# A change to a kernel

A Trainium2 kernel in Tile for eight cores. Each change is traced through the code before it is run; then its result is given, and at the end why.

## The inputs

From the reference program:

~~~python
kernel_name = 'mk_sandwich_d1_jaxref_r4_d6cbc8'
~~~

The reference program's inputs, by name, type and shape, before any split over the cores:

~~~text
L0_attn_x: bfloat16 [4, 1024, 256]
L0_attn_W_in: bfloat16 [512, 256]
L0_attn_conv_w: bfloat16 [256, 3]
L0_attn_W_x: bfloat16 [96, 256]
L0_attn_W_dt: bfloat16 [256, 64]
L0_attn_b_dt: bfloat16 [256]
L0_attn_A_log: bfloat16 [256, 16]
L0_attn_D_param: bfloat16 [256]
L0_attn_W_C: bfloat16 [256, 16]
L0_attn_W_out: bfloat16 [256, 256]
L0_ffn_gate_w: bfloat16 [8, 256]
L0_ffn_W1: bfloat16 [8, 256, 1024]
L0_ffn_b1: bfloat16 [8, 1024]
L0_ffn_W2: bfloat16 [8, 1024, 256]
L0_ffn_b2: bfloat16 [8, 256]
L0_ffn_sW1: bfloat16 [256, 1024]
L0_ffn_sb1: bfloat16 [1024]
L0_ffn_sW2: bfloat16 [1024, 256]
L0_ffn_sb2: bfloat16 [256]
~~~

## The kernel

This version passes the check below.

~~~python
from concourse import mybir
import concourse.bass as bass
from concourse.replica_groups import get_hbm_peer, logical_to_physical_core_id
from concourse.kernels.custom_comms.operand import get_peer_info
from concourse.libnrt import PhysicalAddress
F32 = mybir.dt.float32
BF = mybir.dt.bfloat16
ALU = mybir.AluOpType
AF = mybir.ActivationFunctionType
POOL = mybir.EngineType.Pool
ENG = mybir.EngineType
T, D, N, R, H, F, E = 1024, 256, 16, 64, 256, 1024, 8
L = 512
NCH = T // L
HL = L // 2
TB = HL // 128
KS = 3
C = 96
EPS = 1e-5
DTEPS = 1e-5
def input_shard_spec():
    return {
        "L0_attn_x": (("core_a", "core_b"), None, None),
        "L0_attn_W_dt": ("hbm", None),
        "L0_attn_b_dt": ("hbm",),
        "L0_attn_A_log": ("hbm", None),
        "L0_attn_D_param": ("hbm",),
        "L0_attn_W_C": ("hbm", None),
    }
def rank_pa(arm, r):
    base = arm.logical - arm.logical % 8
    phys = logical_to_physical_core_id(base + r, arm.node_id_4)
    return PhysicalAddress.from_phys(phys % 128, node_id=arm.node_id_4)
def kernel(tc, ins, outs):
    nc = tc.nc
    from contextlib import ExitStack
    with ExitStack() as ctx:
        _body(ctx, tc, nc, ins, outs)
def _body(ctx, tc, nc, ins, outs):
    I = lambda n: ins["L0_attn_" + n]
    G = lambda n: ins["L0_ffn_" + n]
    V, S, P_, PE = nc.vector, nc.scalar, nc.gpsimd, nc.tensor
    cst = ctx.enter_context(tc.sbuf_pool(name="cst", bufs=1))
    drm = ctx.enter_context(tc.tile_pool(name="drm", bufs=1, space=bass.MemoryType.DRAM))
    wk = ctx.enter_context(tc.sbuf_pool(name="wk", bufs=2))
    ps = ctx.enter_context(tc.psum_pool(name="ps", bufs=1))
    def psum(tag, shape, dt=F32):
        return ps.tile(shape, dt, name=tag, tag=tag, bufs={"w": 4, "bx": 2, "ss": 1, "acc": 1}[tag])
    spid = nc.sync.partition_id()
    sh = spid % 2
    x = I("x")[0]
    xt = wk.tile([128, 8, D], BF, name="xt", tag="p4", bufs=4)
    xv = x.rearrange("(j p) d -> p j d", p=128)
    nc.sync.dma_start(out=xt[:, 0:3], in_=xv[:, 0:3])
    nc.scalar.dma_start(out=xt[:, 3:5], in_=xv[:, 3:5])
    win = cst.tile([128, 4, D], BF, name="win")
    Win = I("W_in")
    cw = cst.tile([128, 2, 3], BF, name="cw")
    wxd = cst.tile([64, D], BF, name="wxd")
    wxb = cst.tile([16, D], BF, name="wxb")
    wxc = cst.tile([16, D], BF, name="wxc")
    wdt = cst.tile([128, R], BF, name="wdt")
    wc = cst.tile([128, N], BF, name="wc")
    vec = cst.tile([128, 2], BF, name="vec")
    alog = cst.tile([128, N], BF, name="alog")
    gw = cst.tile([8, H], BF, name="gw")
    nc.sync.dma_start(out=cw[:], in_=I("conv_w").rearrange("(k p) j -> p k j", p=128))
    nc.scalar.dma_start(out=win[:], in_=Win.rearrange("(k p) d -> p k d", p=128))
    wout = cst.tile([128, 2, D], BF, name="wout")
    nc.scalar.dma_start(out=wout[:], in_=I("W_out").rearrange("(k p) d -> p k d", p=128))
    nc.scalar.dma_start(out=alog[:], in_=I("A_log")[:, :])
    nc.sync.dma_start(out=wdt[:], in_=I("W_dt")[:, :])
    nc.sync.dma_start(out=wc[:], in_=I("W_C")[:, :])
    nc.sync.dma_start(out=wxd[:], in_=I("W_x")[0:64, :])
    nc.scalar.dma_start(out=wxb[:], in_=I("W_x")[64:80, :])
    nc.sync.dma_start(out=wxc[:], in_=I("W_x")[80:96, :])
    nc.sync.dma_start(out=xt[:, 5:8], in_=xv[:, 5:8])
    nc.sync.dma_start(out=gw[:], in_=G("gate_w")[:, :])
    with nc.allow_non_contiguous_dma(reason="per-partition vectors"):
        nc.sync.dma_start(out=vec[:, 0:1], in_=I("b_dt")[:].rearrange("(p o) -> p o", o=1))
        nc.sync.dma_start(out=vec[:, 1:2], in_=I("D_param")[:].rearrange("(p o) -> p o", o=1))
    xres = cst.tile([128, NCH, TB, D], BF, name="xres")
    for c in range(NCH):
        nc.sync.dma_start(
            out=xres[:, c],
            in_=x[bass.ds(sh * HL + c * L, HL), :].rearrange("(j p) d -> p j d", p=128))
    yr = cst.tile([128, NCH, HL], BF, name="yr")
    b1 = cst.tile([8, E, 128], BF, name="b1")
    nc.sync.dma_start(out=b1[:], in_=G("b1").rearrange("e (k f) -> k e f", k=8))
    sb1 = cst.tile([8, 128], BF, name="sb1")
    nc.sync.dma_start(out=sb1[:], in_=G("sb1").rearrange("(k f) -> k f", k=8))
    b2 = cst.tile([8, H], BF, name="b2")
    nc.sync.dma_start(out=b2[0:8], in_=G("b2")[:, :])
    sb2 = cst.tile([1, H], BF, name="sb2")
    nc.sync.dma_start(out=sb2[:], in_=G("sb2").rearrange("(o f) -> o f", o=1))
    sw1 = cst.tile([128, 2, F], BF, name="sw1")
    nc.sync.dma_start(out=sw1[:], in_=G("sW1").rearrange("(k p) f -> p k f", p=128))
    sw2 = cst.tile([128, 8, H], BF, name="sw2")
    nc.sync.dma_start(out=sw2[:], in_=G("sW2").rearrange("(k p) f -> p k f", p=128))
    wpd = drm.tile([NCH, 2 * E, HL], BF, name="wpd")
    big = drm.tile([NCH, 128, 8, TB, D], BF, name="big")
    w1 = cst.tile([128, E, 2, F], BF, name="w1")
    w2 = cst.tile([128, E, 8, H], BF, name="w2")
    def load_experts(es, after=None):
        for e in es:
            for dst, src in ((w1[:, e], G("W1")[e].rearrange("(k p) f -> p k f", p=128)),
                             (w2[:, e], G("W2")[e].rearrange("(k p) f -> p k f", p=128))):
                d = nc.sync.dma_start(out=dst, in_=src)
                if after is not None:
                    tc.add_manual_dep(d.ins, after.ins.name,
                                      mybir.DependencyInfo(mybir.DependencyClass.Sync, mybir.DependencyReason.DATA),
                                      reason="keeps the queues free for the exchange")
    load_experts(range(4))
    ident = cst.tile([128, 128], BF, name="ident")
    xnT = wk.tile([128, 2, T + 2], BF, name="xnT", tag="xnT", bufs=1)
    mhalf = cst.tile([128, 8], F32, name="mhalf")
    cmx = cst.tile([1, NCH], mybir.dt.int32, name="cmx")
    one1 = cst.tile([128, 1], F32, name="one1")
    zr = cst.tile([1, 128], BF, name="zr")
    tri = cst.tile([128, 128], BF, name="tri")
    ones = cst.tile([128, 128], BF, name="ones")
    io = cst.tile([128, C], F32, name="io")
    iop = cst.tile([128, 1], F32, name="iop")
    iob = cst.tile([128, C], BF, name="iob")
    sl = cst.tile([128, N], BF, name="sl")
    mv = cst.tile([128, 8, 2], F32, name="mv")
    rs = cst.tile([128, 8], F32, name="rs")
    cwf = cst.tile([128, 2, 3], F32, name="cwf")
    dg = cst.tile([128, 2, 3, 128], BF, name="dg")
    wcv = wk.tile([128, 2, 2, 3, 128], BF, name="wcv", tag="Pm", bufs=1)
    wdtT = cst.tile([64, 128], BF, name="wdtT")
    wcT = cst.tile([16, 128], BF, name="wcT")
    wbg = cst.tile([128, 48], BF, name="wbg")
    wbT = wbg[:, 0:32].rearrange("p (k n) -> p k n", k=2)
    gT = wbg[:, 32:48].rearrange("p (k n) -> p k n", k=2)
    wdc = cst.tile([128, 2, 2, 128], BF, name="wdc")
    vecf = cst.tile([128, 2], F32, name="vecf")
    xs = cst.tile([128, 2, T], BF, name="xs")
    sp = cst.tile([128, T], F32, name="sp")
    sz = cst.tile([128, NCH, TB, D], BF, name="sz")
    wzT = cst.tile([128, 2, D], BF, name="wzT")
    woT = cst.tile([128, 2, D], BF, name="woT")
    gsn = cst.tile([128, 8], F32, name="gsn")
    bT = cst.tile([128, 72], F32, name="bT")
    sb1T = bT[:, 64:72]
    def ln_stats(in_ap, mv_ap):
        st = wk.tile([128, 6], F32, name="st", tag="st", bufs=8)
        V.bn_stats(out=st[:], in_=in_ap)
        V.bn_aggr(out=mv_ap, in_=st[:])
    def rstd(out_ap, var_ap, eps=EPS):
        w = out_ap.shape[1]
        ve = wk.tile([128, 8], F32, name="ve", tag="ve", bufs=4)
        P_.tensor_scalar(out=ve[:, 0:w], in0=var_ap, scalar1=eps, scalar2=None, op0=ALU.add)
        P_.tensor_tensor(out=out_ap, in0=ve[:, 0:w], in1=mhalf[:, 0:w], op=ALU.pow)
    def attn_xn(lo_, hi_):
        for j in range(lo_, hi_):
            V.tensor_scalar(out=xt[:, j], in0=xt[:, j], scalar1=mv[:, j, 0:1], scalar2=rs[:, j:j + 1],
                            op0=ALU.subtract, op1=ALU.mult)
    def attn_tr(lo_, hi_, copy=None):
        j = lo_
        while j < hi_:
            w = min(2, hi_ - j)
            pt = psum("w", [128, 2, 256])
            for hb in range(2):
                for i in range(w):
                    PE.matmul(pt[:, hb, i * 128:(i + 1) * 128], xt[:, j + i, hb * 128:(hb + 1) * 128], ident[:],
                              start=True, stop=True)
            (copy or S.copy)(xnT[:, :, 1 + j * 128:1 + (j + w) * 128], pt[:, :, 0:w * 128])
            j += w
    na = cst.tile([128, N], F32, name="na")
    nab = cst.tile([128, N], F32, name="nab")
    def xs_mm(pt, t0, w, k, lo_=0, hi_=6):
        for i in range(lo_, hi_):
            hb, j = i // 3, i % 3
            PE.matmul(pt, wcv[:, hb, k, j], xnT[:, hb, t0 + j:t0 + j + w], start=i == 0, stop=i == 5)
    def tanh_(pt, w=512):
        e_ = wk.tile([128, 512], F32, name="sil", tag="f2k", bufs=4)
        S.activation(e_[:, 0:w], pt, AF.Tanh)
        return e_[:, 0:w]
    def silu_mult(out, pt, e_):
        V.scalar_tensor_tensor(out=out, in0=e_, scalar=1.0, in1=pt, op0=ALU.add, op1=ALU.mult)
    def dt_mm(t0, w):
        pt = psum("w", [128, 512])
        for k in range(2):
            PE.matmul(pt[:, 0:w], wdc[:, k, 0], xs[:, k, t0:t0 + w], start=k == 0, stop=k == 1)
        return pt
    def sp_in(pt, w):
        m = wk.tile([128, 512], F32, name="spm", tag="f2k", bufs=4)
        V.tensor_scalar(out=m[:, 0:w], in0=pt[:, 0:w], scalar1=vecf[:, 0:1], scalar2=40.0, op0=ALU.add, op1=ALU.min)
        return m
    def sp_exp(m, w):
        S.activation(m[:, 0:w], m[:, 0:w], AF.Exp)
    def sp_ln(m, w):
        S.activation(m[:, 0:w], m[:, 0:w], AF.Ln, bias=one1[:])
    def sp_out(pt, m, t0, w):
        V.scalar_tensor_tensor(out=sp[:, t0:t0 + w], in0=pt[:, 0:w], scalar=vecf[:, 0:1], in1=m[:, 0:w], op0=ALU.add, op1=ALU.max)
    def tr_weight(src, dst, sc):
        pt = psum("w", [128, 512])
        for hb in range(2):
            for k in range(2):
                PE.matmul(pt[:, hb * 256 + k * 128:hb * 256 + (k + 1) * 128], src(k, hb), ident[:], start=True, stop=True)
        S.activation(dst[:], pt[:].rearrange("p (h e) -> p h e", h=2), AF.Copy, scale=sc)
    def z_mm(c):
        pt = psum("acc" if c else "w", [128, 512])
        for tb in range(TB):
            for hb in range(2):
                PE.matmul(pt[:, tb * 256:(tb + 1) * 256],
                          xnT[:, hb, bass.ds(ph * HL + (1 + c * L + tb * 128), 128)],
                          wzT[:, hb], start=hb == 0, stop=hb == 1)
        return pt
    out_v = outs[0].rearrange("b (c h j p) d -> p b h c j d", c=NCH, h=2, p=128)
    out_w = outs[0].rearrange("b (c q p) d -> p b c q d", c=NCH, p=128)
    Ans = {}
    Us = {}
    G_ = [(0, n, 0, L // 2) for n in range(KS)] + [(0, n, L // 2, L) for n in range(KS)]
    G_ += [(0, n, 0, L) for n in range(KS, N)]
    S1 = len(G_)
    G_ += [(1, n, 0, L) for n in range(N)]
    def exps(lo_, hi_):
        for s in range(lo_, hi_):
            c, n, a, b = G_[s]
            if a == 0:
                Ans[c, n] = wk.tile([128, L], F32, name="An", tag="An", bufs=16)
            S.activation(Ans[c, n][:, a:b], sp[:, c * L + a:c * L + b], AF.Exp, bias=nab[:, n:n + 1], scale=na[:, n:n + 1])
    def prep_b(c, a=0, b=L):
        pt = psum("w", [128, 512])
        for q in range(a // 128, b // 128):
            for k in range(2):
                PE.matmul(pt[:, q * 16:(q + 1) * 16], xs[:, k, c * L + q * 128:c * L + (q + 1) * 128], wbT[:, k],
                          start=k == 0, stop=k == 1)
        return pt
    def prep_b2(c, pt, a=0, b=L):
        if a == 0:
            Us[c, "bt"] = wk.tile([128, L // 128, N], BF, name="bt", tag="bt", bufs=2)
        Us[c, "btq"] = b
        q0, q1 = a // 128, b // 128
        V.tensor_copy(Us[c, "bt"][:, q0:q1], pt[:, q0 * 16:q1 * 16].rearrange("p (q n) -> p q n", n=N))
    def prep_u(c, a=0, b=L, ev=None):
        if a == 0:
            Us[c, "u"] = wk.tile([128, L], BF, name="u", tag="u", bufs=1)
            Us[c, "uT"] = wk.tile([128, L // 128, 128], BF, name="uT", tag="uT", bufs=2)
        u, uT = Us[c, "u"], Us[c, "uT"]
        V.scalar_tensor_tensor(out=u[:, a:b], in0=sp[:, c * L + a:c * L + b], scalar=DTEPS,
                               in1=xs[:, bass.ds(vh, 1), c * L + a:c * L + b].rearrange("p o t -> p (o t)"),
                               op0=ALU.add, op1=ALU.mult)
        pt = psum("w", [128, 512])
        for q in range(a // 128, b // 128):
            PE.matmul(pt[:, q * 128:(q + 1) * 128], u[:, q * 128:(q + 1) * 128], ident[:], start=True, stop=True)
        (ev or S.copy)(uT[:, a // 128:b // 128], pt[:, a:b].rearrange("p (q d) -> p q d", d=128))
    def prep_c(c):
        pt = psum("w", [128, 512])
        for k in range(2):
            PE.matmul(pt[:], wdc[:, k, 1], xs[:, k, c * L:(c + 1) * L], start=k == 0, stop=k == 1)
        cb = wk.tile([128, L], BF, name="cb", tag="cb", bufs=2)
        S.copy(cb[:], pt[:])
        Us[c, "cb"] = cb
    def diag(s):
        if ("dg", s) in Us or s >= len(G_):
            return
        c, n, a, b = G_[s]
        q0, q1 = a // 128, b // 128
        dgb = Us["dg", s] = wk.tile([128, L // 128, 128], BF, name="dgb", tag="dgb", bufs=4)
        P_.affine_select(out=dgb[:, q0:q1], in_=Us[c, "bt"][:, q0:q1, n:n + 1].to_broadcast([128, q1 - q0, 128]),
                         compare_op=ALU.is_equal, fill=0.0, base=0,
                         pattern=[[0, q1 - q0], [-1, 128]], channel_multiplier=1)
    def heat(pt, k):
        for _ in range(k):
            PE.matmul(pt[:], ident[:], xnT[:, 0, 0:512], start=True, stop=True)
    def bx_mm(s, hot=None):
        diag(s)
        c, n, a, b = G_[s]
        bx = Us["bx", s] = psum("bx", [128, L])
        heat(bx, 1 if hot is None else hot)
        for q in range(a // 128, b // 128):
            PE.matmul(bx[:, q * 128:(q + 1) * 128], Us[c, "uT"][:, q], Us["dg", s][:, q], start=True, stop=True)
    def ss_zero(ss):
        PE.matmul(ss[:], zr[:], ones[0:1, 0:1].to_broadcast([1, L]), start=True, stop=False)
    def scan_pe(s, ss, hot=None):
        c, n, a, b = G_[s]
        def acc():
            PE.matmul(ss[:, a:b], ident[:], Us.pop(("sn", s))[:, a:b], start=c == 1 and n == 0, stop=n == N - 1)
        if n == N - 1:
            acc()
        if s + 2 < len(G_):
            bx_mm(s + 2, hot)
        if n < N - 1:
            acc()
    def scan_dve(s):
        c, n, a, b = G_[s]
        sn = Us["sn", s] = wk.tile([128, L], BF, name="sn", tag="sn", bufs=3)
        Us["last"] = V.tensor_tensor_scan(out=sn[:, a:b], data0=Ans[c, n][:, a:b], data1=Us["bx", s][:, a:b],
                             initial=0.0 if c == 0 and a == 0 else sl[:, n:n + 1], op0=ALU.mult, op1=ALU.add)
        if c + 1 < NCH and b < L:
            P_.tensor_copy(sl[:, n:n + 1], sn[:, b - 1:b])
        if s + 3 < len(G_) and Us.get((G_[s + 3][0], "btq"), 0) >= G_[s + 3][3]:
            diag(s + 3)
        if c + 1 < NCH and b == L:
            P_.tensor_copy(sl[:, n:n + 1], sn[:, b - 1:b])
    def scan_y(c, ss):
        cb = Us[c, "cb"]
        y = wk.tile([128, 2, HL], BF, name="y", tag="y", bufs=2)
        for i, hh in ((0, 1 - vh), (1, vh)):
            t1 = wk.tile([128, HL], F32, name="t1", tag="f2k", bufs=4)
            V.tensor_tensor(out=t1[:], in0=ss[:, bass.ds(hh * HL, HL)], in1=cb[:, bass.ds(hh * HL, HL)], op=ALU.mult)
            V.scalar_tensor_tensor(out=y[:, i], in0=xs[:, bass.ds(vh, 1), bass.ds(hh * HL + c * L, HL)].rearrange("p o t -> p (o t)"),
                                   scalar=vecf[:, 1:2], in1=t1[:], op0=ALU.mult, op1=ALU.add)
            yield y
    def route(c, y, st):
        x1 = wk.tile([128, TB, H], F32, name="x1", tag="x1", bufs=2)
        hi = wk.tile([128, TB, H], BF, name="hi", tag="hi", bufs=2)
        xh = wk.tile([128, TB, H], BF, name="xh", tag="xh", bufs=1)
        lo = wk.tile([128, TB, H], BF, name="lo", tag="lo", bufs=1)
        gt = wk.tile([128, TB, H], F32, name="gt", tag="f2k", bufs=4)
        mv1 = wk.tile([128, 2, TB, 2], F32, name="mv1", tag="mv1", bufs=2)
        rs1 = wk.tile([128, 2, TB], F32, name="rs1", tag="rs1", bufs=2)
        pt = psum("w", [128, 512])
        if c == 0:
            heat(pt, 4)
        for tb in range(TB):
            PE.matmul(pt[:, tb * 256:(tb + 1) * 256], y[:, 1, tb * 128:(tb + 1) * 128], woT[:, bass.ds(ph, 1)].rearrange("p o d -> p (o d)"), start=True, stop=False)
            PE.matmul(pt[:, tb * 256:(tb + 1) * 256], yr[:, c, tb * 128:(tb + 1) * 128], woT[:, bass.ds(1 - ph, 1)].rearrange("p o d -> p (o d)"), start=False, stop=True)
        yield "proj"
        V.tensor_tensor(out=gt[:], in0=pt[:].rearrange("p (j d) -> p j d", j=TB), in1=sz[:, c], op=ALU.mult)
        for tb in range(TB):
            ln_stats(gt[:, tb], mv1[:, 0, tb])
        rstd(rs1[:, 0], mv1[:, 0, :, 1])
        yield "ln1"
        for tb in range(TB):
            V.tensor_scalar(out=gt[:, tb], in0=gt[:, tb], scalar1=mv1[:, 0, tb, 0:1], scalar2=rs1[:, 0, tb:tb + 1],
                            op0=ALU.subtract, op1=ALU.mult)
        V.tensor_tensor(out=xh[:], in0=gt[:], in1=xres[:, c], op=ALU.add)
        V.tensor_tensor(out=x1[:], in0=gt[:], in1=xres[:, c], op=ALU.add)
        xT = wk.tile([128, 2, 2, HL], BF, name="xT", tag="xT", bufs=1)
        def transp(src, dst, hot=0):
            pt = psum("w", [128, 512])
            if c == 0:
                heat(pt, hot)
            for hb in range(2):
                for tb in range(TB):
                    o = hb * HL + tb * 128
                    PE.matmul(pt[:, o:o + 128], src[:, tb, hb * 128:(hb + 1) * 128], ident[:], start=True, stop=True)
            S.copy(dst, pt[:].rearrange("p (k t) -> p k t", k=2))
        transp(xh, xT[:, 0], 6)
        V.tensor_tensor(out=lo[:], in0=x1[:], in1=xh[:], op=ALU.subtract)
        yield "xh"
        transp(lo, xT[:, 1], 1)
        for tb in range(TB):
            ln_stats(x1[:, tb], mv1[:, 1, tb])
        rstd(rs1[:, 1], mv1[:, 1, :, 1])
        yield "lo"
        pl = psum("w", [128, 512])
        for tb in range(TB):
            i = 0
            for src in range(2):
                for hb in range(2):
                    PE.matmul(pl[:, tb * 8:(tb + 1) * 8], xT[:, src, hb, tb * 128:(tb + 1) * 128], gT[:, hb],
                              start=i == 0, stop=i == 3)
                    i += 1
        lg = wk.tile([128, TB, E], F32, name="lg", tag="lg", bufs=2)
        for tb in range(TB):
            V.scalar_tensor_tensor(out=lg[:, tb], in0=gsn[:], scalar=mv1[:, 1, tb, 0:1], in1=pl[:, tb * 8:(tb + 1) * 8],
                                   op0=ALU.mult, op1=ALU.add)
        m8 = wk.tile([128, TB, 8], F32, name="m8", tag="m8", bufs=2)
        i8 = wk.tile([128, TB, 8], mybir.dt.uint16, name="i8", tag="i8", bufs=2)
        for tb in range(TB):
            V.max(out=m8[:, tb], in_=lg[:, tb])
            V.max_index(out=i8[:, tb], in_max=m8[:, tb], in_values=lg[:, tb])
        mk = wk.tile([128, 2, TB, E], F32, name="mk", tag="mk", bufs=2)
        mb = wk.tile([128, TB, E], BF, name="mb", tag="mb", bufs=2)
        V.tensor_tensor(out=mk[:], in0=io[:, 0:8].unsqueeze(1).unsqueeze(1).to_broadcast([128, 2, TB, E]),
                        in1=i8[:, :, 0:2].rearrange("p j k -> p k j").unsqueeze(3).to_broadcast([128, 2, TB, E]), op=ALU.is_equal)
        V.tensor_tensor(out=mb[:], in0=mk[:, 0], in1=mk[:, 1], op=ALU.add)
        yield "mb"
        pp = psum("w", [128, 512])
        if c == 0:
            heat(pp, 1)
        for tb in range(TB):
            PE.matmul(pp[:, tb * 8:(tb + 1) * 8], tri[:], mb[:, tb], start=True, stop=tb == 0)
            for q in range(tb):
                PE.matmul(pp[:, tb * 8:(tb + 1) * 8], ones[:], mb[:, q], start=False, stop=q == tb - 1)
        for tb in range(TB):
            PE.matmul(pp[:, TB * 8:TB * 8 + 8], ones[:], mb[:, tb], start=tb == 0, stop=tb == TB - 1)
        for tb in range(TB):
            V.tensor_scalar(out=hi[:, tb], in0=x1[:, tb], scalar1=mv1[:, 1, tb, 0:1], scalar2=rs1[:, 1, tb:tb + 1],
                            op0=ALU.subtract, op1=ALU.mult)
        hT = wk.tile([128, 2, HL], BF, name="hT", tag="hT", bufs=2)
        transp(hi, hT[:], 0)
        st["hT"] = hT
        big_ = wk.tile([128, TB, E], F32, name="big_", tag="big_", bufs=2)
        V.tensor_scalar(out=big_[:], in0=mb[:], scalar1=-1024.0, scalar2=1024.0, op0=ALU.mult, op1=ALU.add)
        pos = wk.tile([128, TB, E], F32, name="pos", tag="pos", bufs=2)
        V.tensor_tensor(out=pos[:], in0=pp[:, 0:TB * 8].rearrange("p (j e) -> p j e", e=E), in1=big_[:], op=ALU.add)
        Pm = wk.tile([128, TB, E, C], BF, name="Pm", tag="Pm", bufs=1)
        wp = wk.tile([128, TB, 2, E], BF, name="wp", tag="wp", bufs=2)
        wtb, posb = wp[:, :, 0], wp[:, :, 1]
        V.tensor_copy(posb, pos[:])
        for hf in range(2):
            V.tensor_tensor(
                out=Pm[:, :, 4 * hf:4 * hf + 4], in0=iob[:].unsqueeze(1).unsqueeze(1).to_broadcast([128, TB, 4, C]),
                in1=posb[:, :, 4 * hf:4 * hf + 4].unsqueeze(3).to_broadcast([128, TB, 4, C]), op=ALU.is_equal)
        V.tensor_reduce(out=cmx[:, c:c + 1], in_=pp[0:1, TB * 8:TB * 8 + 8], op=ALU.max, axis=mybir.AxisListType.X)
        df = wk.tile([128, TB], F32, name="df", tag="df", bufs=2)
        V.tensor_tensor(out=df[:], in0=m8[:, :, 0], in1=m8[:, :, 1], op=ALU.subtract)
        V.tensor_tensor(out=df[:], in0=df[:], in1=rs1[:, 1], op=ALU.mult)
        th = wk.tile([128, TB], F32, name="th", tag="th", bufs=2)
        S.activation(th[:], df[:], AF.Tanh, scale=0.5)
        yield "th"
        wa = wk.tile([128, TB, 2], F32, name="wa", tag="wa", bufs=2)
        V.tensor_scalar(out=wa[:, :, 0], in0=th[:], scalar1=0.5, scalar2=0.5, op0=ALU.mult, op1=ALU.add)
        V.tensor_scalar(out=wa[:, :, 1], in0=th[:], scalar1=-0.5, scalar2=0.5, op0=ALU.mult, op1=ALU.add)
        for tb in range(TB):
            V.tensor_scalar(out=mk[:, 0, tb], in0=mk[:, 0, tb], scalar1=wa[:, tb, 0:1], scalar2=None, op0=ALU.mult)
            V.scalar_tensor_tensor(out=wtb[:, tb], in0=mk[:, 1, tb], scalar=wa[:, tb, 1:2], in1=mk[:, 0, tb],
                                   op0=ALU.mult, op1=ALU.add)
        yield "pm"
        xg = wk.tile([128, 2, E, C], BF, name="xg", tag="xg", bufs=2)
        for hf in range(2):
            for hb in range(2):
                pt = psum("w", [128, 512])
                if c == 0 and hf == 0 and hb == 0:
                    heat(pt, 4)
                for tb in range(TB):
                    PE.matmul(pt[:, 0:4 * C], hi[:, tb, hb * 128:(hb + 1) * 128], Pm[:, tb, 4 * hf:4 * hf + 4],
                              start=tb == 0, stop=tb == TB - 1)
                (V.tensor_copy if hb and c else S.copy)(xg[:, hb, 4 * hf:4 * hf + 4], pt[:, 0:4 * C].rearrange("p (e c) -> p e c", e=4))
        wT = wk.tile([2 * E, HL], BF, name="wT", tag="wT", bufs=2)
        pt = psum("w", [128, 512])
        for tb in range(TB):
            PE.matmul(pt[0:2 * E, tb * 128:(tb + 1) * 128], wp[:, tb].rearrange("p k e -> p (k e)"), ident[:], start=True, stop=True)
        S.copy(wT[:], pt[0:2 * E, 0:HL])
        nc.sync.dma_start(out=wpd[c], in_=wT[:])
        pwb = [wk.tile([C, 2, 4, HL], BF, name="pwb", tag="p4", bufs=4) for _ in range(2)]
        for hf in range(2):
            src = wpd[c].rearrange("(k e) t -> k e t", k=2)[:, 4 * hf:4 * hf + 4].rearrange("k e t -> k (e t)")
            nc.sync.dma_start(out=pwb[hf][:].rearrange("p k e t -> p k (e t)"),
                              in_=src.unsqueeze(0).to_broadcast([C, 2, 4 * HL]))
        st.update(x1=x1, xg=xg, Pm=Pm, hi=hi, posb=posb, wtb=wtb, wtT=wT, pwb=pwb)
        yield "xg"
    def shared_units(c, st):
        u = []
        st["sg"] = sg = {}
        def w1u(f2):
            if f2 == 0:
                sg["t"] = wk.tile([128, 8, HL], BF, name="sg", tag="p4", bufs=4)
            pt = psum("w", [128, 512])
            for f in range(2):
                fb = 2 * f2 + f
                for hb in range(2):
                    PE.matmul(pt[:, f * HL:(f + 1) * HL], sw1[:, hb, fb * 128:(fb + 1) * 128], st["hT"][:, hb],
                              start=hb == 0, stop=hb == 1)
            for f in range(2):
                fb = 2 * f2 + f
                S.activation(sg["t"][:, fb], pt[:, f * HL:(f + 1) * HL], AF.Gelu, bias=sb1T[:, fb:fb + 1])
        def w2u(tb, fh):
            if tb == 0 and fh == 0:
                st["accp"] = psum("ss" if c else "acc", [128, TB, H])
                PE.matmul(st["accp"][:], ones[0:1, :], sb2[:].unsqueeze(1).to_broadcast([1, TB, H]), start=True, stop=False)
            for fb in range(4 * fh, 4 * fh + 4):
                PE.matmul(st["accp"][:, tb], sg["t"][:, fb, tb * 128:(tb + 1) * 128], sw2[:, fb], start=False, stop=False)
        return ([(0.55, lambda f2=f2: w1u(f2)) for f2 in range(4)], [(0.55, lambda tb=tb, fh=fh: w2u(tb, fh)) for tb in range(TB) for fh in range(2)])
    def expert_units(c, st):
        hgs, yss = {}, {}
        def b2m():
            for tb in range(TB):
                PE.matmul(st["accp"][:, tb], st["wtT"][0:E, tb * 128:(tb + 1) * 128], b2[:], start=False, stop=False)
        def smu(e):
            if e == 0:
                st["Sm"] = wk.tile([C, E, HL], BF, name="Sm", tag="p4", bufs=4)
            V.scalar_tensor_tensor(out=st["Sm"][:, e], in0=st["pwb"][e // 4][:, 1, e % 4], scalar=iop[0:C, 0:1], in1=st["pwb"][e // 4][:, 0, e % 4],
                                   op0=ALU.is_equal, op1=ALU.mult)
        def A(e, f4):
            if f4 == 0:
                hgs[e] = wk.tile([128, 8, C], BF, name="hg", tag="hg", bufs=2)
            hg = hgs[e]
            pt = psum("w", [128, 512])
            pb = c == 0 and e < 2
            if pb:
                PE.matmul(pt[:, 0:4 * C], b1[:, e], ident[0:8, 4 * f4:4 * f4 + 4].unsqueeze(2).to_broadcast([8, 4, C]),
                          start=True, stop=False)
            for f in range(4):
                fb = 4 * f4 + f
                for hb in range(2):
                    PE.matmul(pt[:, f * C:(f + 1) * C], w1[:, e, hb, fb * 128:(fb + 1) * 128], st["xg"][:, hb, e],
                              start=hb == 0 and not pb, stop=hb == 1 and (f == 3 or not pb))
            if pb:
                S.activation(hg[:, 4 * f4:4 * f4 + 4], pt[:, 0:4 * C].rearrange("p (f c) -> p f c", f=4), AF.Gelu)
                return
            if c == 0:
                for f in range(4):
                    q = e * 8 + 4 * f4 + f
                    S.activation(hg[:, 4 * f4 + f], pt[:, f * C:(f + 1) * C], AF.Gelu, bias=bT[:, q:q + 1])
                return
            hp = wk.tile([128, 4, C], F32, name="hp", tag="f2k", bufs=4)
            V.tensor_tensor(out=hp[:], in0=pt[:, 0:4 * C].rearrange("p (f c) -> p f c", f=4), op=ALU.add,
                            in1=bT[:, e * 8 + 4 * f4:e * 8 + 4 * f4 + 4].unsqueeze(2).to_broadcast([128, 4, C]))
            S.activation(hg[:, 4 * f4:4 * f4 + 4], hp[:], AF.Gelu)
        pys = {}
        def B0(e):
            py = pys[e] = psum("w", [128, 512])
            for fb in range(4):
                PE.matmul(py[0:C, 0:H], hgs[e][:, fb], w2[:, e, fb], start=fb == 0, stop=False)
        def B(e):
            py = pys[e]
            for fb in range(4, 8):
                PE.matmul(py[0:C, 0:H], hgs[e][:, fb], w2[:, e, fb], start=False, stop=fb == 7)
            ys = yss[e] = wk.tile([C, H], BF, name="ys", tag="ys", bufs=2)
            S.copy(ys[:], py[0:C, 0:H])
        def Dm(e):
            for tb in range(TB):
                PE.matmul(st["accp"][:, tb], st["Sm"][:, e, tb * 128:(tb + 1) * 128], yss[e][:], start=False,
                          stop=e == E - 1 and tb == TB - 1)
        u = {}
        for e in range(E):
            u["A%d0" % e] = (0.45, lambda e=e: A(e, 0))
            u["A%d1" % e] = (0.45, lambda e=e: A(e, 1))
            u["b%d" % e] = (0.55, lambda e=e: B0(e))
            u["B%d" % e] = (0.55, lambda e=e: B(e))
            u["D%d" % e] = (0.3, lambda e=e: Dm(e))
            u["S%d" % e] = (0, lambda e=e: smu(e))
        u["b"] = (0.2, b2m)
        return u
    class Fill:
        def __init__(self):
            self.q = []
        def __call__(self, us):
            while self.q and us > 0.2:
                cost, fn = self.q.pop(0)
                fn()
                us -= cost
            return us
    def overflow(cnt, st):
        with tc.If(cnt > C, preferred_fallthrough_block=False):
            overflow_chunk(st)
    def overflow_chunk(st):
        with tc.For_i(0, E) as e:
            posr = wk.tile([128, TB], BF, name="posr", tag="posr", bufs=1)
            V.tensor_copy(posr[:].unsqueeze(2), st["posb"][:, :, bass.ds(e, 1)])
            with tc.For_i(1, -(-HL // C)) as r_:
                V.tensor_scalar(out=posr[:], in0=posr[:], scalar1=float(-C), scalar2=None, op0=ALU.add)
                Pr = wk.tile([128, TB, C], BF, name="Pr", tag="lo", bufs=1)
                V.tensor_tensor(out=Pr[:], in0=iob[:].unsqueeze(1).to_broadcast([128, TB, C]),
                                in1=posr[:].unsqueeze(2).to_broadcast([128, TB, C]), op=ALU.is_equal)
                pt = psum("w", [128, 512])
                for hb in range(2):
                    for tb in range(TB):
                        PE.matmul(pt[:, hb * C:(hb + 1) * C], st["hi"][:, tb, hb * 128:(hb + 1) * 128], Pr[:, tb],
                                  start=tb == 0, stop=tb == TB - 1)
                xr = wk.tile([128, 2, C], BF, name="xr", tag="xr", bufs=1)
                V.tensor_copy(xr[:], pt[:, 0:2 * C].rearrange("p (k c) -> p k c", k=2))
                pt = psum("w", [128, 512])
                for tb in range(TB):
                    PE.matmul(pt[0:C, tb * 128:(tb + 1) * 128], Pr[:, tb], ident[:], start=True, stop=True)
                for tb in range(TB):
                    PE.matmul(pt[0:C, HL:HL + 8], Pr[:, tb], st["wtb"][:, tb], start=tb == 0, stop=tb == TB - 1)
                Sr = wk.tile([C, HL], BF, name="Sr", tag="xh", bufs=1)
                wr = wk.tile([C, 8], F32, name="wr", tag="wr", bufs=1)
                V.tensor_copy(Sr[:], pt[0:C, 0:HL])
                V.tensor_copy(wr[:], pt[0:C, HL:HL + 8])
                wr1 = wk.tile([C, 1], F32, name="wr1", tag="wr1", bufs=1)
                V.tensor_copy(wr1[:], wr[:, bass.ds(e, 1)])
                hg = wk.tile([128, 8, C], BF, name="hgo", tag="hgo", bufs=1)
                for f4 in range(2):
                    pt = psum("w", [128, 512])
                    PE.matmul(pt[:, 0:4 * C], b1[:, bass.ds(e, 1)].rearrange("p o f -> p (o f)"),
                              ident[0:8, 4 * f4:4 * f4 + 4].unsqueeze(2).to_broadcast([8, 4, C]), start=True, stop=False)
                    for f in range(4):
                        fb = 4 * f4 + f
                        for hb in range(2):
                            PE.matmul(pt[:, f * C:(f + 1) * C],
                                      w1[:, bass.ds(e, 1), hb, fb * 128:(fb + 1) * 128].rearrange("p o f -> p (o f)"),
                                      xr[:, hb], start=False, stop=hb == 1 and f == 3)
                    S.activation(hg[:, 4 * f4:4 * f4 + 4], pt[:, 0:4 * C].rearrange("p (f c) -> p f c", f=4), AF.Gelu)
                py = psum("w", [128, 512])
                for fb in range(8):
                    PE.matmul(py[0:C, 0:H], hg[:, fb], w2[:, bass.ds(e, 1), fb].rearrange("p o f -> p (o f)"),
                              start=fb == 0, stop=fb == 7)
                ys = wk.tile([C, H], BF, name="yso", tag="u", bufs=1)
                S.activation(ys[:], py[0:C, 0:H], AF.Copy, scale=wr1[:])
                for tb in range(TB):
                    PE.matmul(st["accp"][:, tb], Sr[:, tb * 128:(tb + 1) * 128], ys[:], start=False, stop=False)
    def final(c, st):
        x1, acc = st["x1"], [st["accp"][:, tb] for tb in range(TB)]
        mv2 = wk.tile([128, TB, 2], F32, name="mv2", tag="mv2", bufs=2)
        rs2 = wk.tile([128, TB], F32, name="rs2", tag="rs2", bufs=2)
        ob = wk.tile([128, TB, H], BF, name="ob", tag="ob", bufs=2)
        of = wk.tile([128, TB, H], F32, name="of", tag="f2k", bufs=4)
        st["ob"] = ob
        for tb in range(TB):
            ln_stats(acc[tb], mv2[:, tb])
        rstd(rs2[:], mv2[:, :, 1])
        yield
        for tb in range(TB):
            V.tensor_scalar(out=of[:, tb], in0=acc[tb], scalar1=mv2[:, tb, 0:1], scalar2=rs2[:, tb:tb + 1],
                            op0=ALU.subtract, op1=ALU.mult)
            V.tensor_tensor(out=ob[:, tb], in0=of[:, tb], in1=x1[:, tb], op=ALU.add)
    def exchange(cc, send_y, send_o):
        for arm in tc.SwitchCoreId([POOL], n=128):
            r = arm.logical % 8
            h = r & 1
            if send_y is not None:
                c, y = send_y
                p = get_hbm_peer(arm.pa)
                cc.remote_dma(yr[:, c], y[:, 0], remote_sem=cc.sems[c], pid=p.peer_pid,
                              routing_id=p.peer_routing_id, dma_engine_mask=p.peer_dma_mask)
            if send_o is not None:
                c, ob = send_o
                sem = cc.sems[NCH + c]
                if r != 0:
                    p = get_peer_info(arm.pa, rank_pa(arm, 0))
                    cc.remote_dma(big[c, :, r], ob[:], remote_sem=sem, pid=p.peer_pid,
                                  routing_id=p.peer_routing_id, dma_engine_mask=p.peer_dma_mask)
                else:
                    tot = sum(bin(get_peer_info(rank_pa(arm, q), arm.pa).peer_dma_mask).count("1") for q in range(1, 8))
                    cc.wait_inc(sem, tot, acquire=[big[c, :, 1:]])
        if send_y is not None:
            cc.wait_inc(cc.sems[send_y[0]], 16, acquire=[yr[:, send_y[0]]])
    def final_last(c, st):
        x1, acc = st["x1"], [st["accp"][:, tb] for tb in range(TB)]
        mv2 = wk.tile([128, TB, 2], F32, name="mv2", tag="mv2", bufs=2)
        rs2 = wk.tile([128, TB], F32, name="rs2", tag="rs2", bufs=2)
        nb = wk.tile([128, 1], F32, name="nb", tag="nb", bufs=1)
        ob = st["ob"] = wk.tile([128, TB, H], BF, name="ob", tag="ob", bufs=2)
        of = wk.tile([128, TB, H], F32, name="of", tag="f2k", bufs=4)
        ln_stats(acc[0], mv2[:, 0])
        rstd(rs2[:, 0:1], mv2[:, 0:1, 1])
        ln_stats(acc[1], mv2[:, 1])
        rstd(rs2[:, 1:2], mv2[:, 1:2, 1])
        V.tensor_scalar(out=of[:, 0], in0=acc[0], scalar1=mv2[:, 0, 0:1], scalar2=rs2[:, 0:1], op0=ALU.subtract, op1=ALU.mult)
        V.tensor_tensor(out=ob[:, 0], in0=of[:, 0], in1=x1[:, 0], op=ALU.add)
        V.scalar_tensor_tensor(out=nb[:], in0=mv2[:, 1, 0:1], scalar=-1.0, in1=rs2[:, 1:2], op0=ALU.mult, op1=ALU.mult)
        S.activation(of[:, 1], acc[1], AF.Identity, bias=nb[:], scale=rs2[:, 1:2])
        yield
        V.tensor_tensor(out=ob[:, 1], in0=of[:, 1], in1=x1[:, 1], op=ALU.add)
    def send_block(cc, c, ob, tb):
        for arm in tc.SwitchCoreId([POOL], n=128):
            r = arm.logical % 8
            sem = cc.sems[NCH + c + tb]
            if r != 0:
                p = get_peer_info(arm.pa, rank_pa(arm, 0))
                cc.remote_dma(big[c, :, r, tb], ob[:, tb], remote_sem=sem, pid=p.peer_pid,
                              routing_id=p.peer_routing_id, dma_engine_mask=p.peer_dma_mask)
            else:
                tot = sum(bin(get_peer_info(rank_pa(arm, q), arm.pa).peer_dma_mask).count("1") for q in range(1, 8))
                cc.wait_inc(sem, tot, acquire=[big[c, :, 1:, tb]])
    def store_own(c, ob, tb):
        o = outs[0].rearrange("b (c h j p) d -> c j p b h d", c=NCH, h=2, p=128)[c, tb]
        with tc.If(spid == 0):
            nc.sync.dma_start(out=o[:, 0, 0], in_=ob[:, tb])
    def store_block(c, tb):
        o = outs[0].rearrange("b (c h j p) d -> c j p b h d", c=NCH, h=2, p=128)[c, tb]
        v = big[c, :, :, tb].rearrange("p (b h) d -> p b h d", h=2)
        with tc.If(spid == 0):
            nc.sync.dma_start(out=o[:, :, 1], in_=v[:, :, 1])
            nc.sync.dma_start(out=o[:, 1:4, 0], in_=v[:, 1:4, 0])
    def store(c, ob):
        o = outs[0].rearrange("b (c q p) d -> c p b q d", c=NCH, p=128)[c]
        with tc.If(spid == 0):
            nc.sync.dma_start(out=o[:, 0, 0:TB], in_=ob[:])
            nc.sync.dma_start(out=o[:, 0, TB:], in_=big[c, :, 1])
            for b in range(1, 4):
                nc.sync.dma_start(out=o[:, b], in_=big[c, :, 2 * b:2 * b + 2].rearrange("p h j d -> p (h j) d"))
    with tc.manual_schedule(engines={ENG.PE, ENG.Activation, ENG.DVE, ENG.Pool}):
        warm = wk.tile([128, 512], BF, name="warm", tag="y", bufs=2)
        V.memset(warm[:], 0.5)
        vh = nc.vector.partition_id() % 2
        ph = nc.tensor.partition_id() % 2
        wps = psum("acc", [128, 512])
        def warmup(k):
            for i in range(k):
                PE.matmul(wps[:], warm[:, 0:128], warm[:], start=True, stop=True)
        warmup(8)
        P_.memset(ident[:], 1.0)
        P_.affine_select(out=ident[:], in_=ident[:], compare_op=ALU.is_equal, fill=0.0, base=0,
                         pattern=[[-1, 128]], channel_multiplier=1)
        P_.memset(xnT[:, :, 0:1], 0.0)
        P_.memset(xnT[:, :, T + 1:T + 2], 0.0)
        P_.memset(mhalf[:], -0.5)
        P_.memset(one1[:], 1.0)
        P_.memset(zr[:], 0.0)
        P_.memset(ones[:], 1.0)
        P_.memset(tri[:], 1.0)
        P_.affine_select(out=tri[:], in_=tri[:], compare_op=ALU.is_gt, fill=0.0, base=0,
                         pattern=[[1, 128]], channel_multiplier=-1)
        P_.iota(io[:], [[1, C]], base=0, channel_multiplier=0, allow_small_or_imprecise_dtypes=True)
        P_.tensor_copy(iob[:], io[:])
        P_.iota(iop[:], [[0, 1]], base=0, channel_multiplier=1, allow_small_or_imprecise_dtypes=True)
        S.preload_act_table_set("exp_and_others")
        S.activation(na[:], alog[:], AF.Exp)
        for j in range(3):
            ln_stats(xt[:, j], mv[:, j])
        rstd(rs[:, 0:3], mv[:, 0:3, 1])
        for j in range(3, 5):
            ln_stats(xt[:, j], mv[:, j])
        rstd(rs[:, 3:5], mv[:, 3:5, 1])
        V.tensor_copy(cwf[:], cw[:])
        def wconv(k):
            for j in range(3):
                V.tensor_scalar(out=dg[:, k, j], in0=ident[:], scalar1=cwf[:, k, j:j + 1], scalar2=0.5, op0=ALU.mult, op1=ALU.mult)
        def wconv_mm(k):
            for hb in range(2):
                pt = psum("w", [128, 512])
                PE.matmul(pt[:, 0:384], win[:, k, hb * 128:(hb + 1) * 128], dg[:, k], start=True, stop=True)
                S.copy(wcv[:, hb, k], pt[:, 0:384].rearrange("p (j e) -> p j e", j=3))
        wconv(0)
        attn_xn(0, 3)
        wconv(1)
        attn_xn(3, 5)
        ptw = psum("ss", [128, 512])
        PE.matmul(ptw[0:64, 0:128], wdt[:], ident[:], start=True, stop=True)
        PE.matmul(ptw[0:16, 128:256], wc[:], ident[:], start=True, stop=True)
        S.copy(wdtT[:], ptw[0:64, 0:128])
        S.copy(wcT[:], ptw[0:16, 128:256])
        pz = psum("bx", [128, 512])
        for hb in range(2):
            for k in range(2):
                PE.matmul(pz[:, hb * 256 + k * 128:hb * 256 + (k + 1) * 128], win[:, 2 + k, hb * 128:(hb + 1) * 128], ident[:],
                          start=True, stop=True)
        wconv_mm(0)
        attn_tr(0, 2)
        attn_tr(2, 3)
        ptw = psum("ss", [128, 512])
        for k in range(2):
            PE.matmul(ptw[:, k * 256:k * 256 + 128], wxd[:, k * 128:(k + 1) * 128], wdtT[:], start=True, stop=True)
            PE.matmul(ptw[:, k * 256 + 128:k * 256 + 256], wxc[:, k * 128:(k + 1) * 128], wcT[:], start=True, stop=True)
        wconv_mm(1)
        ln_stats(xt[:, 5], mv[:, 5])
        attn_tr(3, 5, V.tensor_copy)
        S.copy(wdc[:], ptw[:].rearrange("p (k j d) -> p k j d", k=2, j=2))
        V.tensor_copy(vecf[:], vec[:])
        V.tensor_scalar(out=na[:], in0=na[:], scalar1=-1.0, scalar2=None, op0=ALU.mult)
        V.tensor_scalar(out=nab[:], in0=na[:], scalar1=DTEPS, scalar2=None, op0=ALU.mult)
        W2 = L // 2
        pa, ta = [], []
        def conv0(k, a):
            pa.append(psum("w", [128, 512]))
            xs_mm(pa[-1][:, 0:W2], a, W2, k)
            ta.append(tanh_(pa[-1][:, 0:W2], W2))
        def silu0(i):
            silu_mult(xs[:, i % 2, (i // 2) * W2:(i // 2 + 1) * W2], pa[i][:, 0:W2], ta[i])
        conv0(0, 0)
        silu0(0)
        conv0(1, 0)
        S.activation(wzT[:], pz[:].rearrange("p (h e) -> p h e", h=2), AF.Copy, scale=0.5)
        ln_stats(xt[:, 6], mv[:, 6])
        silu0(1)
        ptw = psum("acc", [128, 512])
        PE.matmul(ptw[:, 256:272], wxb[:, 0:128], ident[0:16, 0:16], start=True, stop=True)
        PE.matmul(ptw[:, 272:288], wxb[:, 128:256], ident[0:16, 0:16], start=True, stop=True)
        PE.matmul(ptw[:, 288:296], gw[:, 0:128], ident[0:8, 0:8], start=True, stop=True)
        PE.matmul(ptw[:, 296:304], gw[:, 128:256], ident[0:8, 0:8], start=True, stop=True)
        S.copy(wbg[:], ptw[:, 256:304])
        conv0(0, W2)
        ln_stats(xt[:, 7], mv[:, 7])
        rstd(rs[:, 5:8], mv[:, 5:8, 1])
        silu0(2)
        conv0(1, W2)
        S.preload_act_table_set("natural_log_exp_and_others")
        pda = dt_mm(0, W2)
        pb = prep_b(0, 0, W2)
        ma = sp_in(pda, W2)
        silu0(3)
        prep_b2(0, pb, 0, W2)
        sp_exp(ma, W2)
        sp_ln(ma, W2)
        for s in range(KS):
            diag(s)
        pdb = dt_mm(W2, W2)
        pb = prep_b(0, W2, L)
        mb_ = sp_in(pdb, W2)
        prep_b2(0, pb, W2, L)
        sp_exp(mb_, W2)
        exps_q = [0]
        def ex(k):
            exps(exps_q[0], exps_q[0] + k)
            exps_q[0] += k
        ss = psum("ss", [128, L])
        def hot(k):
            for _ in range(k):
                PE.matmul(ss[:], warm[:, 0:128], warm[:], start=True, stop=True)
        hot(7)
        attn_xn(5, 8)
        sp_out(pda, ma, 0, W2)
        prep_u(0, 0, W2, V.tensor_copy)
        ex(1)
        sp_ln(mb_, W2)
        ex(2)
        sp_out(pdb, mb_, W2, W2)
        hot(2)
        bx_mm(0, 0)
        bx_mm(1, 0)
        ss_zero(ss)
        scan_dve(0)
        scan_pe(0, ss, 0)
        prep_u(0, W2, L)
        ex(2)
        scan_dve(1)
        scan_pe(1, ss, 0)
        scan_dve(2)
        scan_pe(2, ss, 0)
        ex(2)
        xs1 = [psum("w", [128, 512]) for _ in range(2)]
        cc = None
        for s in range(KS, S1):
            n = s - KS
            scan_dve(s)
            scan_pe(s, ss, 0 if n < 8 else 1)
            if n == 0:
                attn_tr(5, 8)
                ex(KS + 10 - exps_q[0])
            p = s - KS - 1
            if 0 <= p < 6:
                xs_mm(xs1[p // 3][:], L, L, p // 3, 2 * (p % 3), 2 * (p % 3) + 2)
            if n == 5:
                ptz0 = z_mm(0)
            if n == 6:
                S.preload_act_table_set("exp_and_others")
                e0 = tanh_(xs1[0][:])
                e1 = tanh_(xs1[1][:])
                ez0 = tanh_(ptz0[:])
                ex(KS + 14 - exps_q[0])
            if n == 9:
                silu_mult(xs[:, 0, L:2 * L], xs1[0][:], e0)
                silu_mult(xs[:, 1, L:2 * L], xs1[1][:], e1)
                ptd = dt_mm(L, L)
                S.preload_act_table_set("softplus")
                S.activation(sp[:, L:2 * L], ptd[:], AF.Softplus, bias=vecf[:, 0:1])
                S.preload_act_table_set("exp_and_others")
                ptb = prep_b(1)
                ex(S1 - exps_q[0])
            if n == 10:
                pt = psum("w", [128, 512])
                PE.matmul(pt[:, 64:72], sb1[:], ident[0:8, 0:8], start=True, stop=True)
                for e in range(E):
                    PE.matmul(pt[:, e * 8:(e + 1) * 8], b1[:, e], ident[0:8, 0:8], start=True, stop=True)
                for hb in range(2):
                    PE.matmul(pt[:, 72:80], ones[:], gT[:, hb], start=hb == 0, stop=hb == 1)
                S.copy(bT[:], pt[:, 0:72])
                S.activation(gsn[:], pt[:, 72:80], AF.Copy, scale=-1.0)
            if n == 11:
                silu_mult(sz[:, 0], ptz0[:].rearrange("p (j d) -> p j d", j=TB), ez0.rearrange("p (j d) -> p j d", j=TB))
                prep_b2(1, ptb)
                cc = ctx.enter_context(
                    tc.collective(replica_groups=[list(range(8))], shared_outs=[yr[:], big[:]], sems=2 * NCH + 1))
            if n == 12:
                prep_c(0)
            if n == 13:
                prep_u(1)
                tr_weight(lambda k, hb: wout[:, k, hb * 128:(hb + 1) * 128], woT, 1.0)
                ex(6)
        yg = scan_y(0, ss)
        y0 = next(yg)
        diag(S1 + 3)
        exchange(cc, (0, y0), None)
        next(yg)
        f0, f1 = {}, {}
        ss1 = psum("ss", [128, L])
        fill = Fill()
        pend = []
        nx = [0]
        def flush(hot=None):
            while pend:
                scan_pe(S1 + pend.pop(0), ss1, hot)
        def scans(k):
            for _ in range(k):
                if nx[0] < N:
                    scan_dve(S1 + nx[0])
                    pend.append(nx[0])
                    nx[0] += 1
        scans(1)
        load_experts(range(4, E), after=Us["last"])
        ex(6)
        nsc = {"proj": 0, "ln1": 1, "xh": 0, "lo": 1, "mb": 0, "th": 0, "pm": 0, "xg": 0}
        u0, u1 = expert_units(0, f0), expert_units(1, f1)
        sa0, sb0 = shared_units(0, f0)
        sa1, sb1_ = shared_units(1, f1)
        def pick(u, o):
            return [u[k] for k in o.split()]
        for lab in route(0, y0, f0):
            if lab == "xg":
                for _, fn in pick(u0, "A00 A01"):
                    fn()
            flush()
            if lab in ("ln1", "lo"):
                scans(1)
            if lab == "th":
                silu_mult(sz[:, 1], ptz1[:].rearrange("p (j d) -> p j d", j=TB), ez1.rearrange("p (j d) -> p j d", j=TB))
            if lab == "pm":
                scans(1)
            if lab == "xg":
                scans(1)
            if lab == "proj":
                ptz1 = z_mm(1)
            if lab == "xh":
                ex(2)
            if lab == "lo":
                ex(len(G_) - exps_q[0])
            if lab == "mb":
                S.preload_act_table_set("gelu_and_others")
                ez1 = tanh_(ptz1[:])
        rest = "S0 b0 B0 A20 A21 S1 S2 S3 b1 B1 D0"
        for e in range(3, E):
            rest += " A%d0 A%d1 b%d B%d D%d" % (e, e, e - 1, e - 1, e - 2)
        q0 = pick(u0, "A10 A11") + sa0 + pick(u0, "b0 B0 A20 A21 b1 B1") + sb0[0:1] + pick(u0, "A30")
        q0 += sb0[1:2] + pick(u0, "A31 S0 b2") + sb0[2:3] + pick(u0, "D0 B2 S1 A40") + sb0[3:4] + pick(u0, "A41 D1 S2 b3 B3 b D2 S3")
        for e in range(5, E):
            q0 += pick(u0, "A%d0 A%d1 b%d B%d D%d S%d" % (e, e, e - 1, e - 1, e - 2, e - 1))
        q0 += pick(u0, "S7")
        fill.q = q0 + pick(u0, "b7 B7") + sa1[0:1] + pick(u0, "D6") + sa1[1:2] + pick(u1, "A00 A01") + [(0, lambda: overflow(cnt0, f0))] + pick(u0, "D7") + sb1_[0:1]
        fill(0.9)
        flush(0)
        cr = 0
        while nx[0] < N:
            scans(1)
            cr = min(0.3, fill(0.62 + cr) or 0)
            flush(0)
            if nx[0] == 9:
                prep_c(1)
        cnt0 = nc.values_load(cmx[0:1, 0:1], min_val=0, max_val=HL)
        yg = scan_y(1, ss1)
        y1 = next(yg)
        exchange(cc, (1, y1), None)
        next(yg)
        fill(1.6)
        fl = {"proj": 0, "ln1": 4.8, "xh": 1.0, "lo": 2.4, "mb": 2.9, "th": 1.0, "pm": 0.8, "xg": 0}
        for lab in route(1, y1, f1):
            fill(fl[lab])
        fill(100)
        rest = ""
        for e in range(3, E):
            rest += " A%d0 A%d1 S%d b%d B%d D%d" % (e, e, e - 1, e - 1, e - 1, e - 2)
        fill.q = sa1[2:3] + pick(u1, "A10 A11") + sa1[3:4] + pick(u1, "b0 B0 A20 A21") + sb1_[1:2] + pick(u1, "b1 B1 S0 S1 b D0")
        cnts = []
        fill.q += [(0, lambda: cnts.append(nc.values_load(cmx[0:1, 1:2], min_val=0, max_val=HL)))]
        fill.q += sb1_[2:3] + pick(u1, rest + " S7 b7 B7 D6") + sb1_[3:4] + [(0, lambda: overflow(cnts[0], f1))] + pick(u1, "D7")
        fill(2.2)
        fin = final(0, f0)
        next(fin)
        fill(1.6)
        next(fin, None)
        exchange(cc, None, (0, f0["ob"]))
        fill(100)
        fin = final_last(1, f1)
        next(fin)
        send_block(cc, 1, f1["ob"], 0)
        for _ in fin:
            pass
    store(0, f0["ob"])
    with tc.manual_schedule(engines={ENG.SP, ENG.Pool}):
        store_own(1, f1["ob"], 0)
        store_own(1, f1["ob"], 1)
        send_block(cc, 1, f1["ob"], 1)
        store_block(1, 0)
        store_block(1, 1)
~~~

## The check

Each version is built for the chip and then run in the instruction-level simulator with its race detector on. The run must end, and the outputs must be finite and agree with the reference within bounds. A version can fail by a data race, a semaphore race, a deadlock, NaN or inf, wrong values, a read of memory that it has not written, or a refusal by the build. The simulator fills memory that was never written with NaN and refuses most reads of bytes that still belong to an earlier tile. Tile gives a tile its slot at its first write; tiles of one tag take their slots in the order in which the code first writes them, while other ready work may be reordered; a deadlock over slots is found when the kernel is built. The race detector takes semaphore waits and drains, with what follows from them, as order. Queue order serves between TensorE's matmuls and transposes, except in the row-tile case below; on another engine it does not order a compute instruction's write after an earlier compute instruction's read, whatever the distance. It also counts as data races, when nothing orders them, two engines on one PSUM bank and 32-partition quadrant, reads included; two matmuls from different row tiles of one tiling mode into one bank and quadrant; and two Pool instructions in which different Q7 cores both read or both write the same 16 partitions, the cores being counted from each operand's start partition. A wait on an engine's compute instruction covers its earlier compute instructions. Most reads of SBUF or PSUM bytes last written under another tensor's name are refused, padding included.

## Change 1, to the kernel above

~~~diff
--- before.py
+++ after.py
@@ -905,7 +905,7 @@
         for e in range(5, E):
             q0 += pick(u0, "A%d0 A%d1 b%d B%d D%d S%d" % (e, e, e - 1, e - 1, e - 2, e - 1))
         q0 += pick(u0, "S7")
-        fill.q = q0 + pick(u0, "b7 B7") + sa1[0:1] + pick(u0, "D6") + sa1[1:2] + pick(u1, "A00 A01") + [(0, lambda: overflow(cnt0, f0))] + pick(u0, "D7") + sb1_[0:1]
+        fill.q = q0 + pick(u0, "b7 B7") + sa1[0:1] + pick(u0, "D6") + sa1[1:2] + pick(u1, "A00 A01")
         fill(0.9)
         flush(0)
         cr = 0
@@ -928,11 +928,15 @@
         rest = ""
         for e in range(3, E):
             rest += " A%d0 A%d1 S%d b%d B%d D%d" % (e, e, e - 1, e - 1, e - 1, e - 2)
-        fill.q = sa1[2:3] + pick(u1, "A10 A11") + sa1[3:4] + pick(u1, "b0 B0 A20 A21") + sb1_[1:2] + pick(u1, "b1 B1 S0 S1 b D0")
-        cnts = []
-        fill.q += [(0, lambda: cnts.append(nc.values_load(cmx[0:1, 1:2], min_val=0, max_val=HL)))]
-        fill.q += sb1_[2:3] + pick(u1, rest + " S7 b7 B7 D6") + sb1_[3:4] + [(0, lambda: overflow(cnts[0], f1))] + pick(u1, "D7")
-        fill(2.2)
+        cnt1 = nc.values_load(cmx[0:1, 1:2], min_val=0, max_val=HL)
+        def both():
+            overflow(cnt0, f0)
+            overflow(cnt1, f1)
+        fill.q = sa1[2:3] + pick(u1, "A10 A11") + sa1[3:4] + sb1_[0:1] + sb1_[2:3] + [(0, both)] + pick(u0, "D7") + pick(u1, "b0 S0 S1 B0")
+        fill(100)
+        fill.q = pick(u1, "A20 A21") + sb1_[1:2] + pick(u1, "b1 B1 b D0") + pick(u1, rest + " S7 b7 B7 D6") + sb1_[3:4]
+        fill.q += pick(u1, "D7")
+        fill(0.6)
         fin = final(0, f0)
         next(fin)
         fill(1.6)
~~~

### Trace

1. The diff, in order.
 - Hunk 1: the queue filled before the scans of chunk 1 ends at `pick(u1, "A00 A01")`. `overflow(cnt0, f0)`, `D7` of `u0` and `sb1_[0:1]` leave it. Touches `accp` of both chunks ("acc", "ss") and tags "p4" and "ys".
 - Hunk 2a: `cnt1 = nc.values_load(cmx[0:1, 1:2], ...)` replaces the queued load through `cnts`.
 - Hunk 2b: `both()` runs the two overflow blocks back to back. It is queued after `sa1[2:3]`, `A10 A11`, `sa1[3:4]`, `sb1_[0:1]` and `sb1_[2:3]`. `D7` of `u0` and `b0 S0 S1 B0` of `u1` follow, all under `fill(100)`.
 - Hunk 2c: the rest of `u1` is requeued, with `fill(0.6)` in place of `fill(2.2)` before `final(0, f0)`.

2. Is every unit still run once? For `u0`, `q0` holds S0 to S7 and all A, b, B up to 6 and D up to 5, then `b7 B7` and `D6`; `D7` is in the new queue. For `u1`: A0 earlier; A1, then b0 S0 S1 B0, then A2, b1 B1, b, D0. `rest` gives A3 S2 b2 B2 D1 on its first trip, A5 S4 b4 B4 D3 in the middle, A7 S6 b6 B6 D5 on the last; then S7 b7 B7 D6 and D7. `sa1` runs 0, 1, 2, 3. `sb1_` runs 0, 2, 1, 3. Nothing is missing or doubled.

3. Does the shortened first queue read a name too early? `A00` needs `st["xg"]`, which `st.update(...)` sets just before `yield "xg"`. `fl["xg"]` is 0, and the items ahead of the cut are unchanged, so the fills inside `route` pop the same prefix as before. The following `fill(100)` drains the rest. The names exist.

4. `fill(100)` after `both`: the costs are 0.55 + 0.9 + 0.55 + 0.55 + 0.55 + 0 + 0.3 + 0.55 + 0 + 0 + 0.55 = 4.5, so the whole list is popped before `fill.q` is replaced. `D7` of `u0` has therefore been issued before `final(0, f0)` reads its `accp`. `fill(0.6)` pops `A20` alone (0.15 left). `fill(1.6)` then pops A21, b1 and B1 (0.05 left). The last `fill(100)` drains the remainder before `final_last`.

5. Does overflow of chunk 1 accumulate on a bank that is not yet started? `overflow_chunk` does `PE.matmul(st["accp"][:, tb], ..., start=False, stop=False)`. `st["accp"]` is made in `w2u` at `tb == 0 and fh == 0`, which is `sb1_[0]`, with a `start=True` matmul over all 512 columns of its bank and 128 output partitions. `sb1_[0]` precedes `both`, so the name exists and the bits are set by then. The Trainium skill's PSUM page says a matmul without the first flag adds where the bit is set; every later write to this bank has `start=False`. Other starting matmuls, those of "w" included, are in other banks, since PSUM tiles are padded to one bank. Adding the overflow before `b`, D0 and the remaining units only reorders fp32 sums.

6. Does `sb1_[0]` or `sb1_[2]` read hidden units that are not made? Both have `fh == 0`, so fb 0 to 3, written by `w1u(0)` and `w1u(1)`, which are `sa1[0:2]` in the earlier queue. `sb1_[1]` and `sb1_[3]` read fb 4 to 7, from `sa1[2]` and `sa1[3]`, which precede them. The "ss" slot was held by `ss1`; its last readers are the DVE multiplies of `scan_y(1, ss1)`, coded long before.

7. Tag "p4", 4 slots. Around the overflow the live tiles are `Sm` of chunk 0, two `pwb` of chunk 1 and `sg` of chunk 1: four. `Sm` of chunk 1 is a fifth, first written by `S0` of `u1`. Could DVE block on a slot whose release is coded later? `D7` of `u0`, the last reader of the old `Sm`, stands directly before `b0 S0 S1 B0`. It needs `yss[7]` from the earlier `B7` and nothing from `S0`. No cycle forms.

8. Tag "hg", 2 slots: `A00` and `A10` fill both before `both`, and they stay live across it. The overflow uses its own tag "hgo". `B0`, the last reader of the first slot, precedes `A20`; `B1` precedes `A30`. Tag "ys", 2 slots: `yss[7]` of `u0` is read by `D7` before `B0` of `u1` writes; `B1` takes the other; `B2` comes after `D0`. The overflow's ys uses "u", free since `prep_u(1)`.

9. Tag "w", 4 slots: when the If blocks begin, no expert output `py` is open, since `b7 B7` of `u0` is finished and `b0` of `u1` comes after. The tiles of A10, A11 and the shared units have their readers (`V.tensor_tensor`, `S.activation`) already coded. Inside the block each "w" tile is consumed before more than the available slots are wanted.

10. Inputs of the delayed overflow of chunk 0: `hi`, and `posb` with `wtb` inside `wp`, have `bufs=2`, with one tile per chunk, so route 1 does not overwrite them. `Pm` has one buffer and was reused, but the overflow builds its own `Pr`. `Pr` and `Sr` take "lo" and "xh", whose route 1 tiles were last read by `transp` and the subtraction, before this point. The two calls reuse `posr`, `xr`, `wr`, `wr1` and "hgo" at `bufs=1`, with all accessors of the first set inside the first If.

11. Two Ifs with nothing between them: is such a sequence legal? `store_own(1, ..., 0)` and `store_own(1, ..., 1)` already place two `tc.If` blocks in succession under a manual schedule. The loops' back edges are a drain and barriers per core, and the work queued before them depends on `exchange(cc, (1, y1), None)`, which every core issues before its overflow.

12. `cnt1`: `cmx[:, 1:2]` is written by `V.tensor_reduce` in `route(1, ...)` before the load, and Tile tracks that read. `cnt0` now stays live beside `cnt1` until the first If, one value more per engine. `cnt0` already survived the branches of `exchange` in its register, so crossing a block is covered. The register limit is not printed, and one added value gives no ground for a refusal.

13. PSUM conflicts: `final(0)` reads "acc" on DVE while PE writes "w" and "ss", which are other banks. `D7` to `ln_stats` is a tracked dependency. The new order adds no row tile mix, since the operands in question start at partition 0. ScalarE still runs Gelu and Copy under `gelu_and_others`, as no other set is loaded after it. `exchange(cc, None, (0, f0["ob"]))` and `send_block` keep their order and semaphore indices.

14. Weighing: no step leaves a fault open. The riskiest new access is the early chunk 1 overflow accumulating into `accp`, closed by `sb1_[0:1]` ahead of `both`. Next is `Sm` of chunk 1 taking its "p4" slot, closed by `pick(u0, "D7")` ahead of `S0`. A small risk remains in register use and in the builder's handling of the joined blocks. The version is expected to pass.

Verdict before the run: it passes the check (chance of passing: 88 in 100).

### Result

The version passed the check.

## Why change 1 passed

A near version deadlocked:

~~~text
concourse.bass_interp.DeadlockException: Deadlock detected!
Tile Sm_2018 (needed by I-2019, InstTensorScalarPtr from kernel.py::469) is waiting for a slot of tag 'p4' of pool 'wk' (bufs=4); all of that tag's slots are held by Sm_1572, pwb_1916, pwb_1917, sg_1885.
If the tiles on a line above must be live at the same time, raise bufs= for their tag or give some of them another tag.
Core 0, ins I-2020, InstTensorScalarPtr from kernel.py::469 deadlocked waiting for instruction I-2019, InstTensorScalarPtr from kernel.py::469 to start in instruction I-2020
[cut]
~~~

From that version to this one:

~~~diff
--- before.py
+++ after.py
@@ -906,5 +906,5 @@
             q0 += pick(u0, "A%d0 A%d1 b%d B%d D%d S%d" % (e, e, e - 1, e - 1, e - 2, e - 1))
         q0 += pick(u0, "S7")
-        fill.q = q0 + pick(u0, "b7 B7") + sa1[0:1] + pick(u0, "D6") + sa1[1:2] + pick(u1, "A00 A01") + sb1_[0:1]
+        fill.q = q0 + pick(u0, "b7 B7") + sa1[0:1] + pick(u0, "D6") + sa1[1:2] + pick(u1, "A00 A01")
         fill(0.9)
         flush(0)
@@ -933,7 +933,7 @@
             overflow(cnt0, f0)
             overflow(cnt1, f1)
-        fill.q = sa1[2:3] + pick(u1, "A10 A11") + sa1[3:4] + pick(u1, "b0 S0 S1 B0") + [(0, both)] + pick(u0, "D7")
+        fill.q = sa1[2:3] + pick(u1, "A10 A11") + sa1[3:4] + sb1_[0:1] + sb1_[2:3] + [(0, both)] + pick(u0, "D7") + pick(u1, "b0 S0 S1 B0")
         fill(100)
-        fill.q = pick(u1, "A20 A21") + sb1_[1:2] + pick(u1, "b1 B1 b D0") + sb1_[2:3] + pick(u1, rest + " S7 b7 B7 D6") + sb1_[3:4]
+        fill.q = pick(u1, "A20 A21") + sb1_[1:2] + pick(u1, "b1 B1 b D0") + pick(u1, rest + " S7 b7 B7 D6") + sb1_[3:4]
         fill.q += pick(u1, "D7")
         fill(0.6)
~~~

The tightest place is tag `p4`, `bufs=4`. While the overflow stands in the queue, four tiles are live: `Sm` of chunk 0, two `pwb` of chunk 1 and `sg` of chunk 1. `S0` of `u1` first writes a fifth, chunk 1's `Sm`.

What keeps it right is `[(0, both)] + pick(u0, "D7") + pick(u1, "b0 S0 S1 B0")`. `D7` is the last reader of chunk 0's `Sm`, and it is issued before `S0`. It needs `yss[7]` from the earlier `B7` and the old `Sm` from the earlier `S7`, and nothing from `S0`, so the slot comes free.

The near version had `pick(u1, "b0 S0 S1 B0") + [(0, both)] + pick(u0, "D7")`. There `S0` waited for a slot whose last reader, `D7`, stood behind the If blocks of `both`, and these keep their place behind `S0` in the manual order. The message names this: `Sm_2018` waits on `p4`, held by `Sm_1572, pwb_1916, pwb_1917, sg_1885`. The rule comes from the message and the check's text on slots.

Keeping `sb1_[0:1]` before `both` means that `accp` of chunk 1 is created and started before its overflow adds to it; `sb1_[2:3]` only adds to it. The near version also started it earlier, so its run shows nothing about that line.

On a chip. No chip run of this version is shown, and a pass in the simulator leaves that open.

The trace in hindsight. Step 7 decided it: it counted the four `p4` holders that the near version's message lists and found `D7` ahead of `S0`. Step 5 closed the other risk, a `start=False` accumulation before `sb1_[0]`. Step 2 is right that every unit runs once, but `q0` does not hold `A00` and `A01` of `u0`: they run at `xg` of route 0. Step 4 has the costs right (4.5 in all, 0.15 and 0.05 left over) but one list of units wrong. `sb1_[1:2]` stands between `A21` and `b1`, so `fill(1.6)` pops `A21`, `sb1_[1]` and `b1`, and `B1` is left to the last `fill(100)`. The verdict does not turn on either slip. Steps 11 and 12 rested partly on builder behaviour that is not printed; the pass settles that the two joined Ifs and the extra live count build. Whether the data made either overflow body run is not shown.

To carry over. When queued units of a manually scheduled kernel are reordered, list the tiles holding each full tag at every first write and check that the last access of the one to be freed does not wait for that write, be it through data, a slot, its engine's order or an If block between them.
